# A change to a kernel

A Trainium2 kernel in raw Bass. Each change is traced through the code before it is run; then its result is given, and at the end why.

## The inputs

From the reference program:

~~~python
kernel_name = 'mk_adj_ffn_d1_adj_512_6ccd2b'
~~~

The reference program's inputs, by name, type and shape:

~~~text
x: float32 [3327, 512]
adj: float32 [3327, 3327]
L0_gnn_w: float32 [512, 512]
L0_ffn_gw1: float32 [512, 256]
L0_ffn_gb1: float32 [256]
L0_ffn_gw2: float32 [256, 8]
L0_ffn_gb2: float32 [8]
L0_ffn_we1: float32 [8, 512, 1024]
L0_ffn_be1: float32 [8, 1024]
L0_ffn_we2: float32 [8, 1024, 512]
L0_ffn_be2: float32 [8, 512]
~~~

## The kernel

This version passes the check below. Parts that the changes do not touch are left out, as marked.

~~~python
import concourse.bass as bass
from concourse import mybir
from contextlib import ExitStack
F32 = mybir.dt.float32
F32R = mybir.dt.float32r
BF16 = mybir.dt.bfloat16
I32 = mybir.dt.int32
U32 = mybir.dt.uint32
ALU = mybir.AluOpType
ACT = mybir.ActivationFunctionType
AX = mybir.AxisListType
P = 128
N_TOK = 3327
NT = -(-N_TOK // P)
NP = NT * P
D = 512
DC = D // P
GH = 256
GC = GH // P
E = 8
H = 1024
HC = H // P
TOP_K = 2
EPS = 1e-5
S_ROWS = 256
SJ = S_ROWS // P
CAP = -(-NP // S_ROWS) * S_ROWS
STEPS = (TOP_K * NP + E * (S_ROWS - 1)) // S_ROWS
DUMMY = NP
ROWS = NP + S_ROWS
SLOTS = (E + 1) * CAP
CW = 512
CT = CW // P
NCH = -(-NP // CW)
RING = 4
def build(nc, x, adj, adj_t, w, gw1, gb1, gw2, gb2, we1, be1, we2, be2, out):
    ctx = ExitStack()
    with ctx:
        arena = [-(-nc.sbuf_base // 32) * 32]
        def at(name, shape, dt):
            n = 1
            for k in shape[1:]:
                n *= k
            size = -(-n * (2 if dt == BF16 else 4) // 32) * 32
            t = nc.alloc_sbuf_tensor_at(name, shape, dt, offset=arena[0])
            arena[0] += size
            return t
        def sem(name):
            return ctx.enter_context(nc.semaphore(name))
        ident = at("ident", [P, P], F32)
        ones = at("ones", [P, P], F32)
        upper = at("upper", [P, P], BF16)
        ones_bf = at("ones_bf", [P, P], BF16)
        ln_add = at("ln_add", [P, 2], F32)
        ln_pow = at("ln_pow", [P, 2], F32)
        sched = at("sched", [P, STEPS, 2], I32)
        cols8 = at("cols8", [P, E], F32)
        tok_id = at("tok_id", [P, NT], I32)
        base0 = at("base0", [P, E], F32)
        base = at("base", [P, E], F32)
# ... lines 61 to 63 left out
        a_raw = at("a_raw", [P, RING, CW], F32)
        a_hi = at("a_hi", [P, RING, CW], F32R)
        a_lo = at("a_lo", [P, RING, CW], F32R)
        x_in = at("x_in", [P, 2, D], F32)
        x_n = at("x_n", [P, 2, D], F32)
        e_neg = at("e_neg", [P, 2, D], F32)
        stat6 = at("stat6", [P, 2, 6], F32)
        mv = at("mv", [P, NT, 2], F32)
        pk = at("pk", [P, 2, 2], F32)
        rs = at("rs", [P, NT, 2], F32)
        deg = at("deg", [P, NT, 2], F32)
        deg1 = at("deg1", [P, 2, 1], F32)
# ... lines 76 to 78 left out
        mv2 = at("mv2", [P, 2, 2], F32)
        pk2 = at("pk2", [P, 2, 1], F32)
        rstd2 = at("rstd2", [P, 2, 1], F32)
# ... lines 82 to 100 left out
        slot = at("slot", [P, 2, 2, TOP_K], I32)
        pay = at("pay", [P, 2, 2, TOP_K, 2], I32)
# ... lines 103 to 106 left out
        s_i = at("s_i", [P, STEPS], F32)
        past = at("past", [P, STEPS, E], F32)
        past_t = at("past_t", [P, STEPS, E], F32)
        s_e = at("s_e", [P, STEPS], F32)
        s_t = at("s_t", [P, STEPS], F32)
        s_r = at("s_r", [P, STEPS, 2], F32)
        HALF = NP // 2
        rows_at = arena[0]
        row_in = at("row_in", [P, 3, HALF], F32)
        rows_end = arena[0]
        def over(name, shape, dt, place):
            return nc.alloc_sbuf_tensor_at(name, shape, dt, offset=place)
# ... lines 119 to 125 left out
        Y_RING = 6
        y_raw = over("y_raw", [P, Y_RING, D], F32, w_at)
# ... lines 128 to 135 left out
        PRE = SLOTS // P
        pre = over("pre", [P, PRE, 2], I32, common_end + (NT - 1) * D * 4)
        zrow = over("zrow", [P, SJ, D], F32, common_end + (2 * NT - SJ) * D * 4)
# ... lines 139 to 155 left out
        bank = [ctx.enter_context(nc.psum_tensor(f"bank{b}", [P, 512], F32)) for b in range(8)]
        N_SUM = 6
        BZ, BN = 4, 6
        BG, BS = 6, 7
        L_AT, R_AT, C_AT = 0, 32, 64
        xln = nc.dram_tensor("xln", (ROWS, D), F32).ap()
        lists = nc.dram_tensor("lists", (SLOTS, 2), I32).ap()
        consts = sem("consts")
        const_ld = sem("const_ld")
        w_ld = [sem(f"w_ld{d}") for d in range(DC)]
        a_ld = [sem(f"a_ld{i}") for i in range(RING)]
        x_ld = [sem(f"x_ld{i}") for i in range(2)]
        row_ld = [sem(f"row_ld{i}") for i in range(3)]
        pre_st = sem("pre_st")
        pre_rdy = sem("pre_rdy")
        deg_done = sem("deg_done")
        mv_done = sem("mv_done")
        rstd_done = sem("rstd_done")
        dinv_done = sem("dinv_done")
        xn_done = sem("xn_done")
# ... lines 176 to 181 left out
        a_eye = sem("a_eye")
# ... lines 183 to 186 left out
        bank_read = sem("bank_read")
# ... lines 188 to 192 left out
        neg_done = sem("neg_done")
        exp_done = sem("exp_done")
        x1_done = sem("x1_done")
        mv2_done = sem("mv2_done")
        rstd2_done = sem("rstd2_done")
        xl_done = sem("xl_done")
        x1_st = [sem(f"x1_st{i}") for i in range(2)]
        xln_st = [sem(f"xln_st{i}") for i in range(2)]
# ... lines 201 to 212 left out
        route_done = sem("route_done")
        list_st = [sem(f"list_st{q}") for q in range(2)]
        sched_done = sem("sched_done")
        dve_own = sem("dve_own")
        pool_own = sem("pool_own")
# ... lines 218 to 220 left out
        w1_ld = [sem(f"w1_ld{i}") for i in range(4)]
        w2_ld = [sem(f"w2_ld{i}") for i in range(4)]
# ... lines 223 to 242 left out
        units = [(j, c) for c in range(NCH) for j in range(NT)]
        NU = len(units)
        N_PAIR = NT // 2
        def chunk_tiles(c):
            return min(CT, NT - c * CT)
        def first(u):
            return units[u][0] == 0
        def closes(u):
            return units[u][0] == NT - 1
        def on_diagonal(u):
            j, c = units[u]
            return j // CT == c
        def bank_no(t):
            return t % N_SUM
        AHEAD = 2
        def last_unit(c):
            return (c + 1) * NT - 1
# ... lines 260 to 262 left out
            short = c + 1 == NCH - 1 and chunk_tiles(NCH - 1) <= CT // 2
            spread[p] = 2 if short else 1
            pair_at[p] = last_unit(c) + (p - c * CT // 2) * (8 if short else 12)
        STAGE = {"elu0": 1, "elu1": 2, "norm0": 2, "norm1": 3, "xt0": 4, "xt1": 5,
                 "gate": 7, "logit": 9, "rank": 11}
        def stage_at(p, name):
            return pair_at[p] + STAGE[name] * spread[p]
        REACT = RING
        def events(stages, shift):
            found = {}
            for p in range(N_PAIR):
                for name, fn in stages:
                    found.setdefault(stage_at(p, name) + shift, []).append((fn, p))
            return found
        def run(found, u):
            for fn, p in found.pop(u, ()):
                fn(p)
        def finish(found):
            for u in sorted(found):
                run(found, u)
        def dinv(t):
            return rs[:, t, 1:2]
        def wait_unit(eng, u):
            j, c = units[u]
            if closes(u):
                eng.wait_ge(bank_full, c * CT + chunk_tiles(c))
            else:
                eng.wait_ge(unit_done, c * (NT - 1) + j + 1)
        block = ctx.enter_context(nc.Block())
        @block.sync
        def _(sp):
            def load_x(j):
                if j >= 2:
                    sp.wait_ge(xn_done, j - 1)
                sp.dma_start(x_in[:, j % 2, :], x[j * P:(j + 1) * P, :]).then_inc(x_ld[j % 2], 16)
            def load_rows(j):
                for h in range(2):
                    n = 2 * j + h
                    if n >= 3:
                        sp.wait_ge(deg_done, n - 2)
                    sp.dma_start(row_in[:, n % 3, :], adj[j * P:(j + 1) * P, h * HALF:(h + 1) * HALF])\
                      .then_inc(row_ld[n % 3], 16)
            def load_unit(u):
                j, c = units[u]
                if u >= RING:
                    sp.wait_ge(a_lo_done, u - RING + 1)
                n = chunk_tiles(c) * P
                sp.dma_start(a_raw[:, u % RING, 0:n],
                             adj_t[j * P:(j + 1) * P, c * CW:c * CW + n]).then_inc(a_ld[u % RING], 16)
            def load_pair_x(p):
                for q in range(2):
                    if p == 0:
                        sp.wait_ge(xn_done, NT - 1 + q)
                    else:
                        sp.wait_ge(x1_st[q], 16 * p)
                        sp.wait_ge(xl_done, 2 * p - 1 + q)
                    t = 2 * p + q
                    sp.dma_start(x_in[:, q, :], x[t * P:(t + 1) * P, :]).then_inc(x_ld[q], 16)
            sp.dma_start(x_in[:, 0, :], x[0:P, :]).then_inc(x_ld[0], 16)
            for d in range(DC):
                sp.dma_start(w_raw[:, d, :], w[d * P:(d + 1) * P, :]).then_inc(w_ld[d], 16)
            load_x(1)
            for it in range(-4, NT):
                load_unit(it + 4)
                if 0 <= it + 3 < NT:
                    load_rows(it + 3)
                if 2 <= it + 5 < NT:
                    load_x(it + 5)
                if it == 0:
                    sp.dma_start(gw2_sb[:, :, :], gw2.rearrange("(c p) n -> p c n", p=P)).then_inc(const_ld, 16)
                    sp.dma_start(gb1_sb[:, :], gb1).then_inc(const_ld, 16)
                    sp.dma_start(gb2_sb[:, :], gb2.partition_broadcast(P)).then_inc(const_ld, 16)
            sp.wait_ge(deg_done, 2 * NT)
            sp.dma_start(gw1_raw[:, :, :], gw1.rearrange("(c p) n -> p c n", p=P)).then_inc(gw1_ld, 16)
            post = events([("elu0", load_pair_x)], RING)
            for u in range(NT + 4, NU):
                run(post, u)
                load_unit(u)
            finish(post)
            sp.wait_ge(phase1, 2)
            def step_loads(s, first):
                row = sp.value_load(sched[0:1, s, 0:1], min_val=0, max_val=SLOTS - S_ROWS)
                ex = sp.value_load(sched[0:1, s, 1:2], min_val=0, max_val=E - 1)
                if not first:
                    sp.wait_ge(xg_ld, 32 * s)
                sp.dma_start(list_g[:, :, :], lists[bass.ds(row, S_ROWS), :]
                             .rearrange("(p j) c -> p j c", p=P)).then_inc(lg_ld, 16)
                for m in range(4):
                    if not first:
                        sp.wait_ge(w1_lo_done, 4 * (s - 1) + m + 1)
                    sp.dma_start(w1_raw[:, :, m * 256:(m + 1) * 256],
                                 we1[bass.ds(ex, 1), :, m * 256:(m + 1) * 256]
                                 .rearrange("o (c p) n -> p (o c) n", p=P)).then_inc(w1_ld[m], 16)
                if not first:
                    sp.wait_ge(gelu_done, HC * s)
                sp.dma_start(be1_sb[:, :], be1[bass.ds(ex, 1), :, :]
                             .rearrange("o p n -> (o p) n")).then_inc(be1_ld, 16)
                for m in range(4):
                    if not first:
                        sp.wait_ge(w2_lo_done, 4 * (s - 1) + m + 1)
                    sp.dma_start(w2_raw[:, 2 * m:2 * m + 2, :],
                                 we2[bass.ds(ex, 1), m * 256:(m + 1) * 256, :]
                                 .rearrange("o (c p) n -> p (o c) n", p=P)).then_inc(w2_ld[m], 16)
            step_loads(0, True)
            with sp.Fori(1, STEPS) as s:
                step_loads(s, False)
        @block.gpsimd
        def _(pool):
            own = [0]
            def link(ins):
                own[0] += 1
                ins.then_inc(pool_own, 1)
                pool.wait_ge(pool_own, own[0])
            pool.memset(ident[:, :], 0.0).then_inc(pool_own, 1)
            pool.memset(ones[:, :], 1.0).then_inc(pool_own, 1)
            pool.memset(ones_bf[:, :], 1.0).then_inc(pool_own, 1)
            pool.memset(ln_add[:, 0:1], EPS).then_inc(pool_own, 1)
            pool.memset(ln_add[:, 1:2], 1.0).then_inc(pool_own, 1)
            pool.memset(ln_pow[:, :], -0.5).then_inc(pool_own, 1)
            pool.memset(zrow[:, :, :], 0.0).then_inc(pool_own, 1)
            own[0] = 7
            pool.wait_ge(pool_own, own[0])
            link(pool.affine_select(out=ident[:, :], in_=ident[:, :], compare_op=ALU.not_equal, fill=1.0,
                                    base=0, pattern=[[-1, P]], channel_multiplier=1))
            link(pool.affine_select(out=upper[:, :], in_=ones_bf[:, :], compare_op=ALU.is_gt, fill=0.0,
                                    base=0, pattern=[[1, P]], channel_multiplier=-1))
            link(pool.iota(cols8[:, :], [[1, E]], base=0, channel_multiplier=0,
                           allow_small_or_imprecise_dtypes=True))
            link(pool.iota(base0[:, :], [[CAP, E]], base=0, channel_multiplier=0,
                           allow_small_or_imprecise_dtypes=True))
            link(pool.iota(s_i[:, :], [[1, STEPS]], base=0, channel_multiplier=0,
                           allow_small_or_imprecise_dtypes=True))
            link(pool.iota(tok_id[:, :], [[P, NT]], base=0, channel_multiplier=1))
            link(pool.iota(pre[:, :, 0], [[1, PRE]], base=0, channel_multiplier=PRE))
            pool.nop().then_inc(consts, 1)
            pool.dma_start(xln[NP:ROWS, :].rearrange("(j p) n -> p j n", p=P), zrow[:, :, :]).then_inc(pre_st, 16)
            pool.dma_start(out[NP:ROWS, :].rearrange("(j p) n -> p j n", p=P), zrow[:, :, :]).then_inc(pre_st, 16)
            pool.wait_ge(pre_rdy, 1)
            pool.dma_start(lists.rearrange("(p c) k -> p c k", p=P), pre[:, :, :]).then_inc(pre_st, 16)
            def rstd(j):
                k = j % 2
                pool.wait_ge(mv_done, j + 1)
                link(pool.tensor_tensor(pk[:, k, 0:1], mv[:, j, 1:2], ln_add[:, 0:1], ALU.add))
                pool.tensor_tensor(rs[:, j, 0:1], pk[:, k, 0:1], ln_pow[:, 0:1], ALU.pow).then_inc(rstd_done, 1)
            def dinv_make(j):
                k = j % 2
                pool.wait_ge(deg_done, 2 * j + 2)
                link(pool.tensor_tensor(deg1[:, k, :], deg[:, j, 0:1], deg[:, j, 1:2], ALU.add))
                link(pool.tensor_tensor(pk[:, k, 1:2], deg1[:, k, :], ln_add[:, 1:2], ALU.add))
                pool.tensor_tensor(rs[:, j, 1:2], pk[:, k, 1:2], ln_pow[:, 1:2], ALU.pow).then_inc(dinv_done, 1)
            def add_eye(u):
                j, c = units[u]
                a = a_raw[:, u % RING, j % CT * P:(j % CT + 1) * P]
                pool.wait_ge(a_ld[u % RING], 16 * (u // RING + 1))
                pool.tensor_tensor(a, a, ident[:, :], ALU.add).then_inc(a_eye, 1)
            def neg_part(p, q):
                t = 2 * p + q
                pool.wait_ge(bank_read, t + 1)
                if p > 0:
                    pool.wait_ge(x1_done, t - 1)
                pool.tensor_scalar(e_neg[:, q, :], y_raw[:, t % Y_RING, :], 0.0, None, ALU.min).then_inc(neg_done, 1)
            def norm2(p, q):
                for t in (2 * p + q,):
                    pool.wait_ge(mv2_done, t + 1)
                    link(pool.tensor_tensor(pk2[:, q, :], mv2[:, q, 1:2], ln_add[:, 0:1], ALU.add))
                    pool.tensor_tensor(rstd2[:, q, :], pk2[:, q, :], ln_pow[:, 0:1], ALU.pow).then_inc(rstd2_done, 1)
                    pool.dma_start(out[t * P:(t + 1) * P, :], x_in[:, q, :]).then_inc(x1_st[q], 16)
            def store_rows(p, q):
                for t in (2 * p + q,):
                    pool.wait_ge(xl_done, t + 1)
                    pool.dma_start(xln[t * P:(t + 1) * P, :], x_n[:, q, :]).then_inc(xln_st[q], 16)
            def scatter_lists(p):
                pool.wait_ge(route_done, p + 1)
                if p == 0:
                    pool.wait_ge(pre_st, 48)
                for q in range(2):
                    for k in range(TOP_K):
                        pool.indirect_dma_start(
                            out=lists[:, :], out_offset=bass.IndirectOffsetOnAxis(
                                ap=slot[:, p % 2, q, k:k + 1].bitcast(U32), axis=0),
                            in_=pay[:, p % 2, q, k, :], in_offset=None).then_inc(list_st[p % 2], 16)
            for it in range(-4, NT):
                if 0 <= it + 2 < NU and on_diagonal(it + 2):
                    add_eye(it + 2)
                if it + 4 < NT:
                    rstd(it + 4)
                if 0 <= it + 2 < NT:
                    dinv_make(it + 2)
            work = []
            for u in range(NT + 2, NU):
                if on_diagonal(u):
                    work.append((u, 0, add_eye, (u,)))
            for p in range(N_PAIR):
                work.append((stage_at(p, "elu0") + REACT - 1, 1, neg_part, (p, 0)))
                work.append((stage_at(p, "elu1") + REACT - 1, 1, neg_part, (p, 1)))
                work.append((stage_at(p, "norm0") + REACT, 2, norm2, (p, 0)))
                work.append((stage_at(p, "norm1") + REACT, 2, norm2, (p, 1)))
                work.append((stage_at(p, "xt0") + REACT - 1, 3, store_rows, (p, 0)))
# ... lines 461 to 464 left out
            for q in range(2):
                pool.wait_ge(list_st[q], 16 * 2 * TOP_K * ((N_PAIR + 1 - q) // 2))
                pool.wait_ge(x1_st[q], 16 * N_PAIR)
                pool.wait_ge(xln_st[q], 16 * N_PAIR)
            pool.nop().then_inc(phase1, 1)
            pool.wait_ge(phase1, 2)
            def load_for_y(s):
                row = pool.value_load(sched[0:1, s, 0:1], min_val=0, max_val=SLOTS - S_ROWS)
                ex = pool.value_load(sched[0:1, s, 1:2], min_val=0, max_val=E - 1)
                pool.dma_start(list_y[:, :, :], lists[bass.ds(row, S_ROWS), :]
                               .rearrange("(p j) c -> p j c", p=P)).then_inc(ly_ld, 16)
                pool.dma_start(be2_sb[:, :], be2[bass.ds(ex, 1), :]
                               .rearrange("o n -> (o n)").partition_broadcast(P)).then_inc(be2_ld, 16)
            def gather(s, first):
                pool.wait_ge(lg_ld, 16 * s + 16)
                if not first:
                    pool.wait_ge(xe_ready, SJ * s)
                pool.sem_inc(waited, 1)
                for jj in range(SJ):
                    pool.indirect_dma_start(
                        out=x_g[:, jj, :], out_offset=None, in_=xln[:, :],
                        in_offset=bass.IndirectOffsetOnAxis(
                            ap=list_g[:, jj, 0:1].bitcast(U32), axis=0)).then_inc(xg_ld, 16)
            def add_rows(s):
                for jj in range(SJ):
                    pool.wait_ge(yw_done, SJ * s + jj + 1)
                    pool.sem_inc(waited, 1)
                    pool.indirect_dma_start(
                        out=out[:, :], out_offset=bass.IndirectOffsetOnAxis(
                            ap=list_y[:, jj, 0:1].bitcast(U32), axis=0),
                        in_=y_sb[:, jj, :], in_offset=None, compute_op=ALU.add).then_inc(y_add, 16)
                    pool.wait_ge(y_add, 16 * (SJ * s + jj + 1))
# ... lines 497 to 508 left out
            def evac_sums(c):
                for i in range(chunk_tiles(c)):
                    t = c * CT + i
                    act.wait_ge(bank_full, t + 1)
                    act.wait_ge(dinv_done, NT)
                    if t >= Y_RING:
                        act.wait_ge(x1_done, t - Y_RING + 1)
                    act.activation(y_raw[:, t % Y_RING, :], bank[bank_no(t)][:, :], ACT.Copy,
                                   scale=dinv(t)).then_inc(bank_read, 1)
            def exp_neg(p, q):
                t = 2 * p + q
                act.wait_ge(neg_done, t + 1)
                act.activation(e_neg[:, q, :], e_neg[:, q, :], ACT.Exp).then_inc(exp_done, 1)
            def evac_xt(p, q):
                act.wait_ge(xt_ready, 2 * p + q + 1)
                act.activation(xt_hi[:, :, q * P:(q + 1) * P],
                               bank[BG][:, :].rearrange("p (c n) -> p c n", c=DC),
                               ACT.Copy).then_inc(xt_hi_done, 1)
            def relu_gate(p):
                act.wait_ge(g_ready, p + 1)
                act.wait_ge(const_ld, 48)
                for hb in range(GC):
                    act.activation(g_t[:, hb, :], bank[BG][:, hb * 256:(hb + 1) * 256], ACT.Relu,
                                   bias=gb1_sb[:, hb:hb + 1]).then_inc(g_done, 1)
            def exp_logits(p):
                act.wait_ge(lc_done, p + 1)
                act.activation(le[:, :, :], lc[:, :, :], ACT.Exp).then_inc(le_done, 1)
                act.wait_ge(pd_done, p + 1)
                act.activation(pe2[:, :], pd[:, :], ACT.Exp).then_inc(pe2_done, 1)
            def split_gw1(_):
                act.wait_ge(gw1_ld, 16)
                act.activation(gw1_hi[:, :, :], gw1_raw[:, :, :], ACT.Copy).then_inc(gw1_hi_done, 1)
# ... lines 541 to 546 left out
            def degree(j):
                for n in (2 * j, 2 * j + 1):
                    act.wait_ge(row_ld[n % 3], 16 * (n // 3 + 1))
                    act.activation(row_in[:, n % 3, :], row_in[:, n % 3, :], ACT.Copy,
                                   accum_out=deg[:, j, n % 2:n % 2 + 1]).then_inc(deg_done, 1)
            def nt_split(j):
                act.wait_ge(nt_ready, j + 1)
                if j >= 2:
                    act.wait_ge(z_ready, j - 1)
                act.activation(nt_hi[:, j % 2, :, :], bank[BN + j % 2][:, :].rearrange("p (c n) -> p c n", c=DC),
                               ACT.Copy).then_inc(nt_hi_done, 1)
            def zs_split(j):
                act.wait_ge(z_ready, j + 1)
                act.wait_ge(dinv_done, j + 1)
                if j == NT - 1:
                    act.wait_ge(pre_st, 48)
                act.activation(zs_hi[:, j, :], bank[BZ + j % 2][:, :], ACT.Copy, scale=dinv(j)).then_inc(zs_hi_done, 1)
            def a_split(u):
                n = chunk_tiles(units[u][1]) * P
                act.wait_ge(a_ld[u % RING], 16 * (u // RING + 1))
                if on_diagonal(u):
                    act.wait_ge(a_eye, sum(on_diagonal(v) for v in range(u + 1)))
                if u >= RING:
                    wait_unit(act, u - RING)
                act.activation(a_hi[:, u % RING, 0:n], a_raw[:, u % RING, 0:n], ACT.Copy).then_inc(a_hi_done, 1)
# ... lines 572 to 587 left out
            def w1_split(s, m, first):
                act.wait_ge(w1_ld[m], 16 * s + 16)
                if not first:
                    act.wait_ge(h_ready, HC * (s - 1) + 2 * m + 2)
                act.activation(w1_hi[:, :, m * 256:(m + 1) * 256], w1_raw[:, :, m * 256:(m + 1) * 256],
                               ACT.Copy).then_inc(w1_hi_done, 1)
            def w2_split(s, m, first):
                act.wait_ge(w2_ld[m], 16 * s + 16)
                if not first:
                    if m < 3:
                        act.wait_ge(w2_used, 3 * (s - 1) + m + 1)
                    else:
                        act.wait_ge(ye_ready, SJ * s)
                act.activation(w2_hi[:, 2 * m:2 * m + 2, :], w2_raw[:, 2 * m:2 * m + 2, :],
                               ACT.Copy).then_inc(w2_hi_done, 1)
            def xe_split(s):
                for jj in range(SJ):
                    act.wait_ge(xe_ready, SJ * s + jj + 1)
                    act.activation(xe_hi[:, :, jj * P:(jj + 1) * P],
                                   bank[jj][:, :].rearrange("p (c n) -> p c n", c=DC),
                                   ACT.Copy).then_inc(xe_hi_done, 1)
# ... lines 609 to 635 left out
        def _(dve):
            own = [0]
            def link(ins):
                own[0] += 1
                ins.then_inc(dve_own, 1)
                dve.wait_ge(dve_own, own[0])
            dve.wait_ge(consts, 1)
            link(dve.tensor_scalar(pre[:, :, 0], pre[:, :, 0], S_ROWS - 1, None, ALU.bitwise_and))
            link(dve.tensor_scalar(pre[:, :, 0], pre[:, :, 0], float(DUMMY), None, ALU.add))
            link(dve.memset(pre[:, :, 1], 0))
            dve.nop().then_inc(pre_rdy, 1)
            link(dve.tensor_copy(base[:, :], base0[:, :]))
            def stats(j):
                dve.wait_ge(x_ld[j % 2], 16 * (j // 2 + 1))
                link(dve.bn_stats(stat6[:, j % 2, :], x_in[:, j % 2, :]))
                dve.bn_aggr(mv[:, j, :], stat6[:, j % 2, :]).then_inc(mv_done, 1)
            def x_norm(j):
                dve.wait_ge(rstd_done, j + 1)
                dve.wait_ge(mv_done, j + 1)
                if j >= 2:
                    dve.wait_ge(nt_ready, j - 1)
                dve.tensor_scalar(x_n[:, j % 2, :], x_in[:, j % 2, :], mv[:, j, 0:1], rs[:, j, 0:1],
                                  ALU.subtract, ALU.mult).then_inc(xn_done, 1)
            def nt_rest(j):
                dve.wait_ge(nt_hi_done, j + 1)
                dve.tensor_tensor(nt_lo[:, j % 2, :, :], bank[BN + j % 2][:, :].rearrange("p (c n) -> p c n", c=DC),
                                  nt_hi[:, j % 2, :, :].bitcast(F32), ALU.subtract).then_inc(nt_lo_done, 1)
            def zs_rest(j):
                dve.wait_ge(zs_hi_done, j + 1)
                if j == NT - SJ:
                    dve.wait_ge(pre_st, 48)
                dve.scalar_tensor_tensor(zs_lo[:, j, :], bank[BZ + j % 2][:, :], dinv(j),
                                         zs_hi[:, j, :].bitcast(F32), ALU.mult, ALU.subtract).then_inc(zs_lo_done, 1)
            def a_rest(u):
                n = chunk_tiles(units[u][1]) * P
                dve.wait_ge(a_hi_done, u + 1)
                dve.tensor_tensor(a_lo[:, u % RING, 0:n], a_raw[:, u % RING, 0:n],
                                  a_hi[:, u % RING, 0:n].bitcast(F32), ALU.subtract).then_inc(a_lo_done, 1)
            def elu(p, q):
                t = 2 * p + q
                y = y_raw[:, t % Y_RING, :]
                dve.wait_ge(exp_done, t + 1)
                link(dve.scalar_tensor_tensor(y, e_neg[:, q, :], -1.0, y, ALU.add, ALU.max))
                dve.wait_ge(x_ld[q], 16 * (NT // 2 + p + 1))
                dve.tensor_tensor(x_in[:, q, :], y, x_in[:, q, :], ALU.add).then_inc(x1_done, 1)
                dve.wait_ge(x1_done, t + 1)
                link(dve.bn_stats(stat6[:, q, :], x_in[:, q, :]))
                dve.bn_aggr(mv2[:, q, :], stat6[:, q, :]).then_inc(mv2_done, 1)
            def norm(p, q):
                t = 2 * p + q
                dve.wait_ge(rstd2_done, t + 1)
                dve.wait_ge(mv2_done, t + 1)
                if p > 0:
                    dve.wait_ge(xln_st[q], 16 * p)
                dve.tensor_scalar(x_n[:, q, :], x_in[:, q, :], mv2[:, q, 0:1], rstd2[:, q, :],
                                  ALU.subtract, ALU.mult).then_inc(xl_done, 1)
            def xt_rest(p, q):
                dve.wait_ge(xt_hi_done, 2 * p + q + 1)
                dve.tensor_tensor(xt_lo[:, :, q * P:(q + 1) * P],
                                  bank[BG][:, :].rearrange("p (c n) -> p c n", c=DC),
                                  xt_hi[:, :, q * P:(q + 1) * P].bitcast(F32),
                                  ALU.subtract).then_inc(xt_lo_done, 1)
# ... lines 698 to 724 left out
            def slots(p):
# ... lines 726 to 732 left out
                if p >= 2:
                    dve.wait_ge(list_st[b], 16 * 2 * TOP_K * (p // 2))
                link(dve.tensor_copy(slot[:, b, :, :], slotf[:, :, :]))
                link(dve.tensor_copy(pay[:, b, :, :, 0],
                                     tok_id[:, 2 * p:2 * p + 2].unsqueeze(2).to_broadcast([P, 2, TOP_K])))
                link(dve.tensor_copy(pay[:, b, :, :, 1].bitcast(F32), wts[:, :, :]))
                dve.tensor_tensor(base[:, :], base[:, :], bank[BS][:, C_AT:C_AT + E], ALU.add).then_inc(route_done, 1)
                dve.wait_ge(route_done, p + 1)
            def gw1_rest(_):
                dve.wait_ge(gw1_hi_done, 1)
                dve.tensor_tensor(gw1_lo[:, :, :], gw1_raw[:, :, :], gw1_hi[:, :, :].bitcast(F32),
                                  ALU.subtract).then_inc(gw1_lo_done, 1)
            post = events([("elu0", lambda p: elu(p, 0)), ("elu1", lambda p: elu(p, 1)),
                           ("norm0", lambda p: norm(p, 0)), ("norm1", lambda p: norm(p, 1)),
                           ("xt0", lambda p: xt_rest(p, 0)), ("xt1", lambda p: xt_rest(p, 1)),
                           ("logit", experts), ("rank", slots)], REACT)
            post.setdefault(NT + 6, []).append((gw1_rest, None))
            for it in range(-4, NT):
                if it == -2:
                    for d in range(DC):
                        dve.wait_ge(w_hi_done, d + 1)
# ... lines 754 to 758 left out
                    a_rest(it + 2)
                if 0 <= it + 1 < NT:
                    zs_rest(it + 1)
                if 0 <= it + 3 < NT:
                    x_norm(it + 3)
                if it + 4 < NT:
                    stats(it + 4)
            for u in range(NT + 2, NU):
                run(post, u)
                a_rest(u)
# ... lines 769 to 786 left out
            link(dve.tensor_scalar(s_r[:, :, 1], s_e[:, :], float(E - 1), None, ALU.min))
            link(dve.tensor_scalar(s_r[:, :, 0], s_e[:, :], float(CAP), None, ALU.mult))
            link(dve.tensor_tensor(s_r[:, :, 0], s_r[:, :, 0], s_t[:, :], ALU.add))
            dve.tensor_copy(sched[:, :, :], s_r[:, :, :]).then_inc(phase1, 1)
            dve.wait_ge(phase1, 2)
            def w1_rest(s, m):
                dve.wait_ge(w1_hi_done, 4 * s + m + 1)
                dve.tensor_tensor(w1_lo[:, :, m * 256:(m + 1) * 256], w1_raw[:, :, m * 256:(m + 1) * 256],
                                  w1_hi[:, :, m * 256:(m + 1) * 256].bitcast(F32),
                                  ALU.subtract).then_inc(w1_lo_done, 1)
            def w2_rest(s, m):
                dve.wait_ge(w2_hi_done, 4 * s + m + 1)
                dve.tensor_tensor(w2_lo[:, 2 * m:2 * m + 2, :], w2_raw[:, 2 * m:2 * m + 2, :],
                                  w2_hi[:, 2 * m:2 * m + 2, :].bitcast(F32),
                                  ALU.subtract).then_inc(w2_lo_done, 1)
            def xe_rest(s):
                for jj in range(SJ):
                    dve.wait_ge(xe_hi_done, SJ * s + jj + 1)
                    dve.tensor_tensor(xe_lo[:, :, jj * P:(jj + 1) * P],
                                      bank[jj][:, :].rearrange("p (c n) -> p c n", c=DC),
                                      xe_hi[:, :, jj * P:(jj + 1) * P].bitcast(F32),
                                      ALU.subtract).then_inc(xe_lo_done, 1)
# ... lines 809 to 845 left out
            def three(dst, a_h, a_l, b_h, b_l, start, stop):
                pe.matmul(dst, a_h, b_h, start=start, stop=False)
                pe.matmul(dst, a_h, b_l, start=False, stop=False)
                return pe.matmul(dst, a_l, b_h, start=False, stop=stop)
            def transpose_n(j):
                pe.wait_ge(xn_done, j + 1)
                if j >= 2:
                    pe.wait_ge(nt_lo_done, j - 1)
                for d in range(DC):
                    last = pe.transpose(bank[BN + j % 2][:, d * P:(d + 1) * P], x_n[:, j % 2, d * P:(d + 1) * P],
                                        ident[:, :])
                last.then_inc(nt_ready, 1)
# ... lines 858 to 880 left out
            def gate(p):
                pe.wait_ge(xt_lo_done, 2 * p + 2)
                pe.wait_ge(gw1_lo_done, 1)
                for hb in range(GC):
                    for d in range(DC):
                        last = three(bank[BG][:, hb * 256:(hb + 1) * 256],
                                     gw1_hi[:, d, hb * P:(hb + 1) * P], gw1_lo[:, d, hb * P:(hb + 1) * P],
                                     xt_hi[:, d, :], xt_lo[:, d, :], d == 0, d == DC - 1)
                last.then_inc(g_ready, 1)
# ... lines 890 to 899 left out
            def ranks(p):
                pe.wait_ge(mask_done, p + 1)
                r = bank[BS]
                pe.matmul(r[:, R_AT:R_AT + E], upper[:, :], mask[:, 0, :], start=True, stop=True)
                pe.matmul(r[:, R_AT + E:R_AT + 2 * E], upper[:, :], mask[:, 1, :], start=True, stop=False)
                pe.matmul(r[:, R_AT + E:R_AT + 2 * E], ones_bf[:, :], mask[:, 0, :], start=False, stop=True)
                pe.matmul(r[:, C_AT:C_AT + E], ones_bf[:, :], mask[:, 0, :], start=True, stop=False)
                pe.matmul(r[:, C_AT:C_AT + E], ones_bf[:, :], mask[:, 1, :], start=False,
                          stop=True).then_inc(r_ready, 1)
# ... lines 909 to 945 left out
            def transpose_xe(s, first):
                if not first:
                    pe.wait_ge(xe_lo_done, SJ * s)
                for jj in range(SJ):
                    pe.wait_ge(xg_ld, 16 * (SJ * s + SJ))
                    for d in range(DC):
                        last = pe.transpose(bank[jj][:, d * P:(d + 1) * P], x_g[:, jj, d * P:(d + 1) * P],
                                            ident[:, :])
                    last.then_inc(xe_ready, 1)
# ... lines 955 to 986 left out
def kernel(x, adj, L0_gnn_w, L0_ffn_gw1, L0_ffn_gb1, L0_ffn_gw2, L0_ffn_gb2, L0_ffn_we1, L0_ffn_be1,
# ... lines 988 to 1011 left out
    args = [nc.dram_tensor(n, a.shape, mb.dt.from_np(a.dtype), kind="ExternalInput").ap() for n, a in arrays.items()]
    args.append(nc.dram_tensor("out_rows", (ROWS, D), F32, kind="ExternalOutput").ap())
# ... lines 1014 to 1017 left out
~~~

## The check

Each version is built for the chip and then run in the instruction-level simulator with its race detector on. The run must end, and the outputs must be finite and agree with the reference within bounds. A version can fail by a data race, a semaphore race, a deadlock, NaN or inf, wrong values, a read of memory that it has not written, or a refusal by the build. The simulator fills memory that was never written with NaN and refuses most reads of bytes that still belong to an earlier tile. The race detector takes semaphore waits and drains, with what follows from them, as order. Queue order serves between TensorE's matmuls and transposes, except in the row-tile case below; on another engine it does not order a compute instruction's write after an earlier compute instruction's read, whatever the distance. It also counts as data races, when nothing orders them, two engines on one PSUM bank and 32-partition quadrant, reads included; two matmuls from different row tiles of one tiling mode into one bank and quadrant; and two Pool instructions in which different Q7 cores both read or both write the same 16 partitions, the cores being counted from each operand's start partition. A wait on an engine's compute instruction covers its earlier compute instructions. Most reads of SBUF or PSUM bytes last written under another tensor's name are refused, padding included.

## Change 1, to the kernel above

~~~diff
--- before.py
+++ after.py
@@ -33,6 +33,7 @@
 CT = CW // P
 NCH = -(-NP // CW)
 RING = 4
+X_RING = 3
 def build(nc, x, adj, adj_t, w, gw1, gb1, gw2, gb2, we1, be1, we2, be2, out):
     ctx = ExitStack()
     with ctx:
@@ -53,7 +54,7 @@
         ones_bf = at("ones_bf", [P, P], BF16)
         ln_add = at("ln_add", [P, 2], F32)
         ln_pow = at("ln_pow", [P, 2], F32)
-        sched = at("sched", [P, STEPS, 2], I32)
+        sched = at("sched", [P, STEPS, 3], I32)
         cols8 = at("cols8", [P, E], F32)
         tok_id = at("tok_id", [P, NT], I32)
         base0 = at("base0", [P, E], F32)
@@ -64,7 +65,7 @@
         a_raw = at("a_raw", [P, RING, CW], F32)
         a_hi = at("a_hi", [P, RING, CW], F32R)
         a_lo = at("a_lo", [P, RING, CW], F32R)
-        x_in = at("x_in", [P, 2, D], F32)
+        x_in = at("x_in", [P, X_RING, D], F32)
         x_n = at("x_n", [P, 2, D], F32)
         e_neg = at("e_neg", [P, 2, D], F32)
         stat6 = at("stat6", [P, 2, 6], F32)
@@ -109,7 +110,7 @@
         past_t = at("past_t", [P, STEPS, E], F32)
         s_e = at("s_e", [P, STEPS], F32)
         s_t = at("s_t", [P, STEPS], F32)
-        s_r = at("s_r", [P, STEPS, 2], F32)
+        s_r = at("s_r", [P, STEPS, 3], F32)
         HALF = NP // 2
         rows_at = arena[0]
         row_in = at("row_in", [P, 3, HALF], F32)
@@ -164,7 +165,8 @@
         const_ld = sem("const_ld")
         w_ld = [sem(f"w_ld{d}") for d in range(DC)]
         a_ld = [sem(f"a_ld{i}") for i in range(RING)]
-        x_ld = [sem(f"x_ld{i}") for i in range(2)]
+        x_ld = [sem(f"x_ld{i}") for i in range(X_RING)]
+        x2_ld = [sem(f"x2_ld{i}") for i in range(2)]
         row_ld = [sem(f"row_ld{i}") for i in range(3)]
         pre_st = sem("pre_st")
         pre_rdy = sem("pre_rdy")
@@ -263,7 +265,7 @@
             short = c + 1 == NCH - 1 and chunk_tiles(NCH - 1) <= CT // 2
             spread[p] = 2 if short else 1
             pair_at[p] = last_unit(c) + (p - c * CT // 2) * (8 if short else 12)
-        STAGE = {"elu0": 1, "elu1": 2, "norm0": 2, "norm1": 3, "xt0": 4, "xt1": 5,
+        STAGE = {"neg": 0, "elu0": 1, "elu1": 2, "norm0": 2, "norm1": 3, "xt0": 4, "xt1": 5,
                  "gate": 7, "logit": 9, "rank": 11}
         def stage_at(p, name):
             return pair_at[p] + STAGE[name] * spread[p]
@@ -292,9 +294,9 @@
         @block.sync
         def _(sp):
             def load_x(j):
-                if j >= 2:
-                    sp.wait_ge(xn_done, j - 1)
-                sp.dma_start(x_in[:, j % 2, :], x[j * P:(j + 1) * P, :]).then_inc(x_ld[j % 2], 16)
+                if j >= X_RING:
+                    sp.wait_ge(xn_done, j - X_RING + 1)
+                sp.dma_start(x_in[:, j % X_RING, :], x[j * P:(j + 1) * P, :]).then_inc(x_ld[j % X_RING], 16)
             def load_rows(j):
                 for h in range(2):
                     n = 2 * j + h
@@ -312,22 +314,23 @@
             def load_pair_x(p):
                 for q in range(2):
                     if p == 0:
-                        sp.wait_ge(xn_done, NT - 1 + q)
+                        sp.wait_ge(xn_done, NT)
                     else:
                         sp.wait_ge(x1_st[q], 16 * p)
                         sp.wait_ge(xl_done, 2 * p - 1 + q)
                     t = 2 * p + q
-                    sp.dma_start(x_in[:, q, :], x[t * P:(t + 1) * P, :]).then_inc(x_ld[q], 16)
+                    sp.dma_start(x_in[:, q, :], x[t * P:(t + 1) * P, :]).then_inc(x2_ld[q], 16)
             sp.dma_start(x_in[:, 0, :], x[0:P, :]).then_inc(x_ld[0], 16)
             for d in range(DC):
                 sp.dma_start(w_raw[:, d, :], w[d * P:(d + 1) * P, :]).then_inc(w_ld[d], 16)
             load_x(1)
+            load_x(2)
             for it in range(-4, NT):
                 load_unit(it + 4)
+                if X_RING <= it + 6 < NT:
+                    load_x(it + 6)
                 if 0 <= it + 3 < NT:
                     load_rows(it + 3)
-                if 2 <= it + 5 < NT:
-                    load_x(it + 5)
                 if it == 0:
                     sp.dma_start(gw2_sb[:, :, :], gw2.rearrange("(c p) n -> p c n", p=P)).then_inc(const_ld, 16)
                     sp.dma_start(gb1_sb[:, :], gb1).then_inc(const_ld, 16)
@@ -343,6 +346,7 @@
             def step_loads(s, first):
                 row = sp.value_load(sched[0:1, s, 0:1], min_val=0, max_val=SLOTS - S_ROWS)
                 ex = sp.value_load(sched[0:1, s, 1:2], min_val=0, max_val=E - 1)
+                new = None if first else sp.value_load(sched[0:1, s, 2:3], min_val=0, max_val=1)
                 if not first:
                     sp.wait_ge(xg_ld, 32 * s)
                 sp.dma_start(list_g[:, :, :], lists[bass.ds(row, S_ROWS), :]
@@ -352,7 +356,7 @@
                         sp.wait_ge(w1_lo_done, 4 * (s - 1) + m + 1)
                     sp.dma_start(w1_raw[:, :, m * 256:(m + 1) * 256],
                                  we1[bass.ds(ex, 1), :, m * 256:(m + 1) * 256]
-                                 .rearrange("o (c p) n -> p (o c) n", p=P)).then_inc(w1_ld[m], 16)
+                                 .rearrange("o (c p) n -> p (o c) n", p=P), cond=new).then_inc(w1_ld[m], 16)
                 if not first:
                     sp.wait_ge(gelu_done, HC * s)
                 sp.dma_start(be1_sb[:, :], be1[bass.ds(ex, 1), :, :]
@@ -362,7 +366,7 @@
                         sp.wait_ge(w2_lo_done, 4 * (s - 1) + m + 1)
                     sp.dma_start(w2_raw[:, 2 * m:2 * m + 2, :],
                                  we2[bass.ds(ex, 1), m * 256:(m + 1) * 256, :]
-                                 .rearrange("o (c p) n -> p (o c) n", p=P)).then_inc(w2_ld[m], 16)
+                                 .rearrange("o (c p) n -> p (o c) n", p=P), cond=new).then_inc(w2_ld[m], 16)
             step_loads(0, True)
             with sp.Fori(1, STEPS) as s:
                 step_loads(s, False)
@@ -379,26 +383,11 @@
             pool.memset(ln_add[:, 0:1], EPS).then_inc(pool_own, 1)
             pool.memset(ln_add[:, 1:2], 1.0).then_inc(pool_own, 1)
             pool.memset(ln_pow[:, :], -0.5).then_inc(pool_own, 1)
-            pool.memset(zrow[:, :, :], 0.0).then_inc(pool_own, 1)
-            own[0] = 7
+            own[0] = 6
             pool.wait_ge(pool_own, own[0])
             link(pool.affine_select(out=ident[:, :], in_=ident[:, :], compare_op=ALU.not_equal, fill=1.0,
                                     base=0, pattern=[[-1, P]], channel_multiplier=1))
-            link(pool.affine_select(out=upper[:, :], in_=ones_bf[:, :], compare_op=ALU.is_gt, fill=0.0,
-                                    base=0, pattern=[[1, P]], channel_multiplier=-1))
-            link(pool.iota(cols8[:, :], [[1, E]], base=0, channel_multiplier=0,
-                           allow_small_or_imprecise_dtypes=True))
-            link(pool.iota(base0[:, :], [[CAP, E]], base=0, channel_multiplier=0,
-                           allow_small_or_imprecise_dtypes=True))
-            link(pool.iota(s_i[:, :], [[1, STEPS]], base=0, channel_multiplier=0,
-                           allow_small_or_imprecise_dtypes=True))
-            link(pool.iota(tok_id[:, :], [[P, NT]], base=0, channel_multiplier=1))
-            link(pool.iota(pre[:, :, 0], [[1, PRE]], base=0, channel_multiplier=PRE))
             pool.nop().then_inc(consts, 1)
-            pool.dma_start(xln[NP:ROWS, :].rearrange("(j p) n -> p j n", p=P), zrow[:, :, :]).then_inc(pre_st, 16)
-            pool.dma_start(out[NP:ROWS, :].rearrange("(j p) n -> p j n", p=P), zrow[:, :, :]).then_inc(pre_st, 16)
-            pool.wait_ge(pre_rdy, 1)
-            pool.dma_start(lists.rearrange("(p c) k -> p c k", p=P), pre[:, :, :]).then_inc(pre_st, 16)
             def rstd(j):
                 k = j % 2
                 pool.wait_ge(mv_done, j + 1)
@@ -415,12 +404,6 @@
                 a = a_raw[:, u % RING, j % CT * P:(j % CT + 1) * P]
                 pool.wait_ge(a_ld[u % RING], 16 * (u // RING + 1))
                 pool.tensor_tensor(a, a, ident[:, :], ALU.add).then_inc(a_eye, 1)
-            def neg_part(p, q):
-                t = 2 * p + q
-                pool.wait_ge(bank_read, t + 1)
-                if p > 0:
-                    pool.wait_ge(x1_done, t - 1)
-                pool.tensor_scalar(e_neg[:, q, :], y_raw[:, t % Y_RING, :], 0.0, None, ALU.min).then_inc(neg_done, 1)
             def norm2(p, q):
                 for t in (2 * p + q,):
                     pool.wait_ge(mv2_done, t + 1)
@@ -441,20 +424,37 @@
                             out=lists[:, :], out_offset=bass.IndirectOffsetOnAxis(
                                 ap=slot[:, p % 2, q, k:k + 1].bitcast(U32), axis=0),
                             in_=pay[:, p % 2, q, k, :], in_offset=None).then_inc(list_st[p % 2], 16)
-            for it in range(-4, NT):
-                if 0 <= it + 2 < NU and on_diagonal(it + 2):
+            rstd(0)
+            rstd(1)
+            rstd(2)
+            link(pool.affine_select(out=upper[:, :], in_=ones_bf[:, :], compare_op=ALU.is_gt, fill=0.0,
+                                    base=0, pattern=[[1, P]], channel_multiplier=-1))
+            link(pool.iota(cols8[:, :], [[1, E]], base=0, channel_multiplier=0,
+                           allow_small_or_imprecise_dtypes=True))
+            link(pool.iota(base0[:, :], [[CAP, E]], base=0, channel_multiplier=0,
+                           allow_small_or_imprecise_dtypes=True))
+            link(pool.iota(s_i[:, :], [[1, STEPS]], base=0, channel_multiplier=0,
+                           allow_small_or_imprecise_dtypes=True))
+            link(pool.iota(tok_id[:, :], [[P, NT]], base=0, channel_multiplier=1))
+            link(pool.iota(pre[:, :, 0], [[1, PRE]], base=0, channel_multiplier=PRE))
+            link(pool.memset(zrow[:, :, :], 0.0))
+            pool.nop().then_inc(consts, 1)
+            pool.dma_start(xln[NP:ROWS, :].rearrange("(j p) n -> p j n", p=P), zrow[:, :, :]).then_inc(pre_st, 16)
+            pool.dma_start(out[NP:ROWS, :].rearrange("(j p) n -> p j n", p=P), zrow[:, :, :]).then_inc(pre_st, 16)
+            pool.wait_ge(pre_rdy, 1)
+            pool.dma_start(lists.rearrange("(p c) k -> p c k", p=P), pre[:, :, :]).then_inc(pre_st, 16)
+            for it in range(-2, NT):
+                if on_diagonal(it + 2):
                     add_eye(it + 2)
-                if it + 4 < NT:
+                if 3 <= it + 4 < NT:
                     rstd(it + 4)
-                if 0 <= it + 2 < NT:
+                if it + 2 < NT:
                     dinv_make(it + 2)
             work = []
             for u in range(NT + 2, NU):
                 if on_diagonal(u):
                     work.append((u, 0, add_eye, (u,)))
             for p in range(N_PAIR):
-                work.append((stage_at(p, "elu0") + REACT - 1, 1, neg_part, (p, 0)))
-                work.append((stage_at(p, "elu1") + REACT - 1, 1, neg_part, (p, 1)))
                 work.append((stage_at(p, "norm0") + REACT, 2, norm2, (p, 0)))
                 work.append((stage_at(p, "norm1") + REACT, 2, norm2, (p, 1)))
                 work.append((stage_at(p, "xt0") + REACT - 1, 3, store_rows, (p, 0)))
@@ -639,22 +639,16 @@
                 own[0] += 1
                 ins.then_inc(dve_own, 1)
                 dve.wait_ge(dve_own, own[0])
-            dve.wait_ge(consts, 1)
-            link(dve.tensor_scalar(pre[:, :, 0], pre[:, :, 0], S_ROWS - 1, None, ALU.bitwise_and))
-            link(dve.tensor_scalar(pre[:, :, 0], pre[:, :, 0], float(DUMMY), None, ALU.add))
-            link(dve.memset(pre[:, :, 1], 0))
-            dve.nop().then_inc(pre_rdy, 1)
-            link(dve.tensor_copy(base[:, :], base0[:, :]))
             def stats(j):
-                dve.wait_ge(x_ld[j % 2], 16 * (j // 2 + 1))
-                link(dve.bn_stats(stat6[:, j % 2, :], x_in[:, j % 2, :]))
+                dve.wait_ge(x_ld[j % X_RING], 16 * (j // X_RING + 1))
+                link(dve.bn_stats(stat6[:, j % 2, :], x_in[:, j % X_RING, :]))
                 dve.bn_aggr(mv[:, j, :], stat6[:, j % 2, :]).then_inc(mv_done, 1)
             def x_norm(j):
                 dve.wait_ge(rstd_done, j + 1)
                 dve.wait_ge(mv_done, j + 1)
                 if j >= 2:
                     dve.wait_ge(nt_ready, j - 1)
-                dve.tensor_scalar(x_n[:, j % 2, :], x_in[:, j % 2, :], mv[:, j, 0:1], rs[:, j, 0:1],
+                dve.tensor_scalar(x_n[:, j % 2, :], x_in[:, j % X_RING, :], mv[:, j, 0:1], rs[:, j, 0:1],
                                   ALU.subtract, ALU.mult).then_inc(xn_done, 1)
             def nt_rest(j):
                 dve.wait_ge(nt_hi_done, j + 1)
@@ -671,12 +665,16 @@
                 dve.wait_ge(a_hi_done, u + 1)
                 dve.tensor_tensor(a_lo[:, u % RING, 0:n], a_raw[:, u % RING, 0:n],
                                   a_hi[:, u % RING, 0:n].bitcast(F32), ALU.subtract).then_inc(a_lo_done, 1)
+            def neg_part(p, q):
+                t = 2 * p + q
+                dve.wait_ge(bank_read, t + 1)
+                dve.tensor_scalar(e_neg[:, q, :], y_raw[:, t % Y_RING, :], 0.0, None, ALU.min).then_inc(neg_done, 1)
             def elu(p, q):
                 t = 2 * p + q
                 y = y_raw[:, t % Y_RING, :]
                 dve.wait_ge(exp_done, t + 1)
                 link(dve.scalar_tensor_tensor(y, e_neg[:, q, :], -1.0, y, ALU.add, ALU.max))
-                dve.wait_ge(x_ld[q], 16 * (NT // 2 + p + 1))
+                dve.wait_ge(x2_ld[q], 16 * (p + 1))
                 dve.tensor_tensor(x_in[:, q, :], y, x_in[:, q, :], ALU.add).then_inc(x1_done, 1)
                 dve.wait_ge(x1_done, t + 1)
                 link(dve.bn_stats(stat6[:, q, :], x_in[:, q, :]))
@@ -742,12 +740,20 @@
                 dve.wait_ge(gw1_hi_done, 1)
                 dve.tensor_tensor(gw1_lo[:, :, :], gw1_raw[:, :, :], gw1_hi[:, :, :].bitcast(F32),
                                   ALU.subtract).then_inc(gw1_lo_done, 1)
-            post = events([("elu0", lambda p: elu(p, 0)), ("elu1", lambda p: elu(p, 1)),
+            post = events([("neg", lambda p: (neg_part(p, 0), neg_part(p, 1))),
+                           ("elu0", lambda p: elu(p, 0)), ("elu1", lambda p: elu(p, 1)),
                            ("norm0", lambda p: norm(p, 0)), ("norm1", lambda p: norm(p, 1)),
                            ("xt0", lambda p: xt_rest(p, 0)), ("xt1", lambda p: xt_rest(p, 1)),
                            ("logit", experts), ("rank", slots)], REACT)
             post.setdefault(NT + 6, []).append((gw1_rest, None))
-            for it in range(-4, NT):
+            stats(0)
+            x_norm(0)
+            stats(1)
+            for it in range(-2, NT):
+                if it + 3 < NT:
+                    x_norm(it + 3)
+                if it + 4 < NT:
+                    stats(it + 4)
                 if it == -2:
                     for d in range(DC):
                         dve.wait_ge(w_hi_done, d + 1)
@@ -759,10 +765,13 @@
                     a_rest(it + 2)
                 if 0 <= it + 1 < NT:
                     zs_rest(it + 1)
-                if 0 <= it + 3 < NT:
-                    x_norm(it + 3)
-                if it + 4 < NT:
-                    stats(it + 4)
+                if it == 0:
+                    dve.wait_ge(consts, 2)
+                    link(dve.tensor_scalar(pre[:, :, 0], pre[:, :, 0], S_ROWS - 1, None, ALU.bitwise_and))
+                    link(dve.tensor_scalar(pre[:, :, 0], pre[:, :, 0], float(DUMMY), None, ALU.add))
+                    link(dve.memset(pre[:, :, 1], 0))
+                    dve.nop().then_inc(pre_rdy, 1)
+                    link(dve.tensor_copy(base[:, :], base0[:, :]))
             for u in range(NT + 2, NU):
                 run(post, u)
                 a_rest(u)
@@ -787,6 +796,8 @@
             link(dve.tensor_scalar(s_r[:, :, 1], s_e[:, :], float(E - 1), None, ALU.min))
             link(dve.tensor_scalar(s_r[:, :, 0], s_e[:, :], float(CAP), None, ALU.mult))
             link(dve.tensor_tensor(s_r[:, :, 0], s_r[:, :, 0], s_t[:, :], ALU.add))
+            link(dve.memset(s_r[:, 0, 2:3], 1.0))
+            link(dve.tensor_tensor(s_r[:, 1:STEPS, 2], s_r[:, 1:STEPS, 1], s_r[:, 0:STEPS - 1, 1], ALU.not_equal))
             dve.tensor_copy(sched[:, :, :], s_r[:, :, :]).then_inc(phase1, 1)
             dve.wait_ge(phase1, 2)
             def w1_rest(s, m):
~~~

### Trace

1. The diff, in order:
- Constants and shapes: `X_RING = 3`; `sched` and `s_r` go from 2 to 3 columns; `x_in` goes from 2 to 3 slots.
- Semaphores: `x_ld` becomes three, and `x2_ld[0..1]` is new. `STAGE` gains "neg".
- Sync: `load_x` uses the ring of 3 and runs one load further ahead; `load_pair_x` waits `xn_done >= NT` and counts on `x2_ld`; `step_loads` loads a flag `new` from column 2 and passes `cond=new` to the w1 and w2 loads.
- Pool head: only the memsets, `ident` and a first `consts` remain. The `upper`, iota, `zrow` and `pre` work, the `pre_st` DMAs and the `pre_rdy` wait move behind `rstd(0..2)`.
- Pool loop: starts at -2; `rstd` starts from 3; `neg_part` leaves Pool.
- DVE: the `pre`/`base` block moves to the end of trip `it == 0` behind `consts >= 2`; `stats`, `x_norm` and `stats` come ahead of the loop; the loop starts at -2 with `x_norm` and `stats` first; `neg_part` arrives.
- DVE tail: two writes of `s_r` column 2.

2. x ring. NT = ceil(3327/128) = 26. `load_x(3)` writes slot 0 after `sp.wait_ge(xn_done, 1)`, when `x_norm(0)` has read it. `bn_stats` of tile 0 was linked before that. `load_x(25)` waits for `xn_done >= 23`, and tile 22 was the last occupant of slot 1. `stats(25)` waits `x_ld[1] >= 16*9`; the tiles on that slot are 1, 4, ..., 25, which is nine. The counts agree.

3. Second use of `x_in`. Does `load_pair_x(0)` overwrite a live slot? It waits for `xn_done >= 26`, so every phase-one read is over. `elu` then waits `x2_ld[q] >= 16*(p+1)`, matching one load per pair and slot. This closes at `sp.wait_ge(xn_done, NT)`.

4. `stat6` has two slots. `stats(2)` rewrites slot 0 after `bn_aggr` of tile 0 read it. Between them stands `x_norm(0)`, which waits `mv_done >= 1`, so the read is complete. `stats(3)` comes after `x_norm(2)`, which waits `mv_done >= 3`. Both are ordered.

5. `pk` on Pool. `rstd(2)` writes `pk[:,0,0:1]`, which the pow of `rstd(0)` read. The link in `rstd(1)` waits on a later Pool compute instruction, and a wait on a compute instruction covers the engine's earlier compute instructions. Closed.

6. `neg_part` on DVE. The removed block carried `wait_ge(x1_done, t - 1)`, protecting `e_neg` from being rewritten before `elu` read it. On DVE that reader is the linked `scalar_tensor_tensor` in `elu`, so `own` already orders it. `bank_read >= t + 1` still guards the `y_raw` read.

7. Order of the moved Pool block. Pool now runs: `rstd(0)`, `rstd(1)`, `rstd(2)`, the links, the second `consts` increment, two DMAs, `pool.wait_ge(pre_rdy, 1)`, the `lists` DMA, and only then `for it in range(-2, NT)`. Can Pool get through `rstd(2)`? It needs `mv_done >= 3`. DVE gives 1 at `stats(0)`, 2 at `stats(1)`, and 3 at `stats(2)` in trip -2, after `x_norm(1)`, which needs only `rstd_done >= 2`. So Pool reaches `consts = 2` and stops at `pre_rdy`.

8. Who gives `pre_rdy`? The printed increment is `dve.nop().then_inc(pre_rdy, 1)`, now inside `if it == 0:` at the end of that trip. What must DVE pass before it?
- Trip -2: `x_norm(1)`, `stats(2)`, the `w_hi_done` waits, then `a_rest(it + 2)`, whose guard is on a left-out line.
- Trip -1: `x_norm(2)` needs `rstd_done >= 3`, which is available; `stats(3)` follows. Then `if 0 <= it + 1 < NT: zs_rest(it + 1)` is true with it + 1 = 0, so `zs_rest(0)` runs.
- Trip 0: `x_norm(3)`, `stats(4)`, `a_rest(2)` and `zs_rest(1)` all come before the `pre` block.

9. `zs_rest(0)` traced back. It waits `dve.wait_ge(zs_hi_done, 1)`. The increment is on ACT in `zs_split(0)`, which waits `act.wait_ge(dinv_done, j + 1)`, here 1. `dinv_done` is incremented in `dinv_make` on Pool, first called as `dinv_make(0)` in Pool trip -2. That trip lies behind `pool.wait_ge(pre_rdy, 1)`. The cycle is DVE `zs_rest(0)` to ACT `zs_split(0)` to Pool `dinv_make(0)` to Pool's `pre_rdy` wait to DVE trip 0. Nothing in the chain can move.

10. Does the hang depend on that one wait? Two more lie before the `pre` block.
- `a_rest(0)` waits `a_hi_done >= 1`. Unit 0 has j = 0 and c = 0, so it is on the diagonal, and `a_split(0)` waits `a_eye >= 1`. `add_eye(0)` also sits in Pool trip -2, behind `pre_rdy`. If the left-out guard admits it + 2 = 0, DVE stops already in trip -2.
- `x_norm(3)`, first in DVE trip 0, waits `rstd_done >= 4`. `rstd(3)` is called in Pool trip -1, again behind `pre_rdy`. This needs no left-out line: both ends are printed in full.

11. In the former order the `pre` block was the first thing DVE did, and Pool waited for it before any loop work, so the same wait was harmless. Moving only DVE's part below work that Pool does after the wait makes the circle.

12. Remaining places, briefly. `s_r` column 2 is written in full: entry 0 by memset, 1 to STEPS - 1 by `not_equal`, before the copy into `sched`. The `cond=new` loads depend on how a skipped DMA counts its semaphore, on which the Trainium skill does not say. These lie in phase two, which is never reached. The first `consts` increment follows the linked `ident`; the PE waits on it are not printed.

13. Weighing. The ring, the `stat6` reuse and the moved `neg_part` are ordered. The circle through `pre_rdy` holds on every schedule, within the first loop trips, before any routing or output. The forecast is a deadlock: Pool held at `pre_rdy`, DVE at `a_rest(0)` or `zs_rest(0)`, ACT behind Pool.

Verdict before the run: it deadlocks (chance of passing: 3 in 100).

### Result

The version deadlocked.

~~~text
DeadlockException: Deadlock detected!
simulate(): machine quiescent with 12 timeline(s) still parked — deadlock:
  Core 0: PL waits for DVE, DVE waits for ACT, ACT waits for PL.
  The program has branches, so an instruction said to be still to come may never run.
  Core 0: PL is stuck at I-1015 (DMACopy, kernel.py:445): pre_rdy (Sem119) is 0 and must be >= 1. DVE I-3254 (EventSemaphore, just before kernel.py:774) would add 1, but comes 18 instructions after I-3218, where DVE is stuck.
  Core 0: DVE is stuck at I-3218 (TensorTensor, kernel.py:666): a_hi_done (Sem132) is 0 and must be >= 1. ACT I-1875 (Activation, kernel.py:571) would add 1, but ACT is stuck at it; 181 more instructions would add to it.
  Core 0: ACT is stuck at I-1875 (Activation, kernel.py:571): a_eye (Sem131) is 0 and must be >= 1. PL I-1017 (TensorTensor, kernel.py:406) would add 1, but comes 1 instruction after I-1015, where PL is stuck; 25 more instructions would add to it.
  Core 0: PE is stuck at I-5357 (EventSemaphore, just before kernel.py:866): xn_done (Sem124) is 2 and must be >= 3. DVE I-3222 (TensorScalarPtr, kernel.py:651) would add 1, but comes 2 instructions after I-3218, where DVE is stuck;
~~~

## Trying a fix

Steps 7 to 9 name Pool's `pre_rdy` wait ahead of its loop, and step 10 the tighter circle in the message: Pool at `pre_rdy` 0, DVE in `a_rest(0)` at `a_hi_done` 0, ACT in `a_split(0)` at `a_eye` 0. PE's `xn_done` 2 follows from DVE; its line is cut.

~~~diff
--- before.py
+++ after.py
@@ -442,6 +442,4 @@
             pool.dma_start(xln[NP:ROWS, :].rearrange("(j p) n -> p j n", p=P), zrow[:, :, :]).then_inc(pre_st, 16)
             pool.dma_start(out[NP:ROWS, :].rearrange("(j p) n -> p j n", p=P), zrow[:, :, :]).then_inc(pre_st, 16)
-            pool.wait_ge(pre_rdy, 1)
-            pool.dma_start(lists.rearrange("(p c) k -> p c k", p=P), pre[:, :, :]).then_inc(pre_st, 16)
             for it in range(-2, NT):
                 if on_diagonal(it + 2):
@@ -451,4 +449,7 @@
                 if it + 2 < NT:
                     dinv_make(it + 2)
+                if it == 1:
+                    pool.wait_ge(pre_rdy, 1)
+                    pool.dma_start(lists.rearrange("(p c) k -> p c k", p=P), pre[:, :, :]).then_inc(pre_st, 16)
             work = []
             for u in range(NT + 2, NU):
~~~

At the end of Pool trip 1, `rstd(5)` has already waited for `stats(5)`, which follows DVE's `pre` block, so the `pre_rdy` wait cannot hold Pool there. `add_eye(0)` to `add_eye(3)` are also issued by then. The three `pre_st` increments still total 48, well before `zs_rest(24)`. The remaining risk is what this hang hid: how a skipped `cond=new` load counts on `w1_ld` and `w2_ld`, and unprinted loop orders. Passing is likely. Chance of passing: 82 in 100.

The patched version passed the check.

The run confirms that the circle is gone and that no second fault stood behind it in this check; the patched version was not run on a chip. The patch cures the fault: by the end of Pool's trip 1, `rstd(5)` has waited for a `stats(5)` that DVE reaches only after the `pre` block. It keeps the whole change and gives up only the early issue of the `lists` DMA.

## Why change 1 failed

Rule: an instruction behind a wait on its own queue cannot supply what that wait depends on. It follows from the code and the message. Before the change the same Pool wait was harmless, because the `pre` block came first on DVE and needed only `consts`. The Trainium skill's page on debugging hangs lists unsatisfiable semaphore waits as a cause of hangs, so a chip would hang too (not run).

The trace in hindsight. The forecast was right. Steps 7 and 8 decided it by setting Pool's `pre_rdy` wait against the new place of its increment. Step 9 follows a valid circle through `zs_rest(0)`, but DVE stops earlier, at the `a_rest(0)` case of step 10, which rested on a left-out guard. The deadlock message settles that guard: `a_rest(0)` does run in trip -2.

Step 10 is false in "Two more lie before the `pre` block". Besides `zs_rest(0)` and the two it names, `zs_rest(1)` in trip 0 is one more: it depends on `dinv_make(1)`, in Pool's trip -1. By the same left-out guard, `a_rest(1)` and `a_rest(2)` are likely two others, since units 1 and 2 are diagonal. Step 13 is false in "before any routing or output": Pool issues the zero store to `out[NP:ROWS, :]` ahead of its `pre_rdy` wait.

The deadlock left open the doubt in step 12 about `cond=new`. The patched version keeps those lines unchanged and passed, so their semaphore counts hold in this check.

To carry over. When setup work that one engine signals and another waits for is moved later, list everything the signalling engine must now pass before its increment, and check that none of it is supplied, directly or through a third engine, by work queued behind the other engine's wait.
